# A change to a kernel

A Trainium2 kernel in raw Bass for eight cores. Each change is traced through the code before it is run; then its result is given, and at the end why.

## The inputs

The reference program's inputs, by name, type and shape, before any split over the cores:

~~~text
L0_attn_x: float32 [16, 2048, 1024]
L0_attn_past_kv: float32 [16, 64, 64]
L0_attn_W_qkv: float32 [1024, 3072]
L0_attn_gn_weight: float32 [16]
L0_attn_gn_bias: float32 [16]
L0_ffn_Wq: float32 [1024, 2560]
L0_ffn_Wkv: float32 [1024, 5120]
L0_ffn_Ws: float32 [1024, 40]
L0_ffn_Wd: float32 [1024, 40]
L0_ffn_Wo: float32 [64, 5120]
~~~

## The kernel

This version passes the check below. Parts that the changes do not touch are left out, as marked.

~~~python
import numpy as np
import ml_dtypes
import concourse.bass as bass
import concourse.mybir as mybir
from concourse.alu_op_type import AluOpType as OP
from concourse.bass_utils import run_bass_kernel_spmd
from contextlib import ExitStack
F32 = mybir.dt.float32
BF16 = mybir.dt.bfloat16
AF = mybir.ActivationFunctionType
AX = mybir.AxisListType
NB = 2
T = 2048
C = 1024
NT = 16
NCT = 8
NH = 16
NP = 8
EF = 5
NPF = 4
NPAIR = 8
EPS = 1e-5
MARGIN = 1.01
SEMS = (
    "c0", "const", "pkvz", "pkvd", "pkv", "mbz", "wsd", "whl", "wlow", "dg0", "dg1",
    "xl0", "xl1", "xl2", "bs", "lst", "lnl", "rstd", "nrm", "th0", "th1", "tl0", "tl1",
    "wB0", "wB1", "pj", "qk", "vv", "qg", "kt", "kd", "st", "sm", "um", "rec", "mb", "ro", "re", "rs", "rst0", "rst1",
    "gnv", "gnr", "gna", "gnw", "rrl", "tm", "xb", "x1", "xst0", "xst1", "xst2", "hic", "lo", "lge", "gc", "gat",
    "wF0", "wF1", "wF2", "gt", "ac", "su", "qt0", "qt1", "sq", "mx", "gm", "ga", "gd", "bc", "vo",
    "sg", "ex", "pv", "rl", "oe", "wo", "zp", "ze", "xr0", "xr1", "yv", "yo0", "yo1",
)
def make_consts():
    c = {}
    c["c_identb"] = np.eye(128, dtype=np.float32).astype(ml_dtypes.bfloat16)
    gamma = 1.0 - 2.0 ** (-5.0 - np.arange(NH, dtype=np.float64))
    s = np.arange(128, dtype=np.float64)
    dm = np.zeros((128, NH, 128), np.float64)
    for h in range(NH):
        diff = s[None, :] - s[:, None]
        dm[:, h, :] = np.where(diff >= 0, np.power(gamma[h], np.maximum(diff, 0.0)), 0.0)
    c["c_dmask"] = dm.reshape(128, NH * 128).astype(np.float32)
    gq = np.zeros((128, NP, 128), np.float64)
    g128 = np.zeros((128, NP), np.float64)
    for p in range(NP):
        for hh in range(2):
            gq[64 * hh:64 * hh + 64, p, :] = np.power(gamma[2 * p + hh], s + 1.0)[None, :]
            g128[64 * hh:64 * hh + 64, p] = gamma[2 * p + hh] ** 128
    c["c_gq"] = gq.reshape(128, NP * 128).astype(np.float32)
    c["c_g128"] = g128.astype(np.float32)
    c["c_kdec"] = np.power(gamma[None, :], 127.0 - s[:, None]).astype(np.float32)
    c["c_mean"] = np.full((128, 128), 1.0 / 128.0, np.float32)
    e2 = np.zeros((128, 2), np.float32)
    e2[0:64, 0] = 1.0
    e2[64:128, 1] = 1.0
    c["c_e2"] = e2.astype(ml_dtypes.bfloat16)
    two = np.zeros((2, 130), np.float32)
    two[:, 0:128] = 1.0
    two[0, 128] = -1.0
    two[1, 129] = -1.0
    c["c_two"] = two
    cc = np.zeros((128, 8), np.float32)
    cc[:, 0] = EPS
    cc[:, 1] = 1e-30
    cc[:, 2] = np.log(0.125 * MARGIN)
    cc[:, 3:8] = np.arange(5)[None, :]
    c["c_cols"] = cc
    return c
def run(S):
    def step(name, i):
        next(S[name][i], None)
    def rest(name, i):
        for _ in S[name][i]:
            pass
# ... lines 74 to 80 left out
    for q in range(2 * NP):
        for i, ch in enumerate("rdrdrddrdrrddrrddrddrd"):
            if ch == "r":
                step("ret", q)
            elif q + 1 < 2 * NP:
                step("qkv", q + 1)
            else:
                step("proj", 0)
            if q < NP:
# ... lines 90 to 135 left out
def build():
    nc = bass.Bass("TRN2", target_bir_lowering=False)
    d = {}
    d["x"] = nc.dram_tensor("x", [NB, T, C], F32, kind="ExternalInput").ap()
    d["Wqkv"] = nc.dram_tensor("Wqkv", [C, 3 * C], F32, kind="ExternalInput").ap()
    d["pkv"] = nc.dram_tensor("pkv", [NP, 128, 64], F32, kind="ExternalInput").ap()
    d["gnw"] = nc.dram_tensor("gnw", [NH], F32, kind="ExternalInput").ap()
    d["gnb"] = nc.dram_tensor("gnb", [NH], F32, kind="ExternalInput").ap()
    d["Wq"] = nc.dram_tensor("Wq", [C, 2560], F32, kind="ExternalInput").ap()
    d["Wkv"] = nc.dram_tensor("Wkv", [C, 5120], F32, kind="ExternalInput").ap()
    d["Wswd"] = nc.dram_tensor("Wswd", [C, 80], F32, kind="ExternalInput").ap()
    d["Wo"] = nc.dram_tensor("Wo", [320, 1024], F32, kind="ExternalInput").ap()
    for k, v in make_consts().items():
        dt = BF16 if v.dtype == ml_dtypes.bfloat16 else F32
        d[k] = nc.dram_tensor(k, list(v.shape), dt, kind="ExternalInput").ap()
    d["y"] = nc.dram_tensor("y", [NB, T, C], F32, kind="ExternalOutput").ap()
    x1d = nc.dram_tensor("x1d", [NB, T, C], F32).ap()
    rd = nc.dram_tensor("rd", [NB, T, C], BF16).ap()
    with ExitStack() as top:
        def sb(st, name, shape, dt):
            return st.enter_context(nc.sbuf_tensor(name, shape, dt))
        identb = sb(top, "identb", [128, 128], BF16)
        g128 = sb(top, "g128", [128, NP], F32)
        kdec = sb(top, "kdec", [128, NH], F32)
        meanm = sb(top, "meanm", [128, 128], F32)
        e2 = sb(top, "e2", [128, 2], BF16)
        two = sb(top, "two", [2, 130], F32)
        cols = sb(top, "cols", [128, 8], F32)
        gnwB = sb(top, "gnwB", [128, NH], F32)
        gnbB = sb(top, "gnbB", [128, NH], F32)
        whi = sb(top, "whi", [128, 8 * 80], BF16)
        wlo = sb(top, "wlo", [128, 8 * 80], BF16)
        gates_f = [sb(top, f"gatesf{i}", [128, NT * 80], F32) for i in range(2)]
        wsdf = gates_f[1]
        mask_b = [sb(top, f"maskb{i}", [128, NT * 80], BF16) for i in range(2)]
        mv = sb(top, "mv", [128, 2 * NT], F32)
        lnv = sb(top, "lnv", [128, NT], F32)
        rstd = sb(top, "rstd", [128, NT], F32)
        st12 = sb(top, "st12", [128, 12], F32)
        gnst = sb(top, "gnst", [128, 32 * 6], F32)
        gnc = sb(top, "gnc", [128, 48], F32)
        nm = sb(top, "nm", [2, 16], F32)
        bias = sb(top, "bias", [128, 4], F32)
        rl = sb(top, "rl", [128, 8], F32)
        sq = sb(top, "sq", [128, 512], BF16)
        acc = [sb(top, f"acc{i}", [128, 256], F32) for i in range(2)]
        qs = [sb(top, f"qs{i}", [128, 512], BF16) for i in range(2)]
        xn = [sb(top, f"xn{i}", [128, NCT * T], BF16) for i in range(2)]
        wF = [sb(top, f"wF{i}", [128, 8 * 640], BF16) for i in range(2)]
        with ExitStack() as p4:
# ... lines 186 to 188 left out
            prod = [sb(p4, f"prod{i}", [128, 1280], BF16) for i in range(3)]
            wF.append(sb(p4, "wF2", [128, 8 * 640], BF16))
            qT.append(sb(p4, "qT1", [128, T], BF16))
            kT.append(sb(p4, "kT1", [128, T], BF16))
            va.append(sb(p4, "va1", [128, 32 * 65], BF16))
            P = [[sb(p4, f"P{i}{j}", [128, 512], BF16) for j in range(2)] for i in range(4)]
            o_all = sb(p4, "oall", [128, NT * 512], BF16)
            with ExitStack() as p3:
                xs = [sb(p3, f"xs{i}", [128, C], F32) for i in range(3)]
                tmp = sb(p3, "tmp", [128, C], F32)
                hi = [sb(p3, f"hi{i}", [128, C], BF16) for i in range(2)]
                lo = sb(p3, "lo", [128, C], BF16)
                xlT = [sb(p3, f"xlT{i}", [128, C], BF16) for i in range(2)]
                rr = sb(p3, "rr", [128, C], BF16)
                ge = sb(p3, "ge", [128, 320], F32)
                gs = sb(p3, "gs", [128, 320], F32)
                gcnt = sb(p3, "gcnt", [128, 320], F32)
                gcmp = ge
            with ExitStack() as p5:
                wo = sb(p5, "wo", [128, 3 * 1024], BF16)
                x1s = [sb(p5, f"x1s{i}", [128, C], F32) for i in range(2)]
                zprod = [sb(p5, f"zp{i}", [128, 8 * 320], BF16) for i in range(2)]
                zT = [sb(p5, f"zT{i}", [128, 384], BF16) for i in range(2)]
        with ExitStack() as p2:
            qB = [sb(p2, "qB0", [128, T], BF16)]
            kB = [sb(p2, "kB0", [128, T], BF16)]
            vB = [sb(p2, "vB0", [128, T], BF16)]
            wB = [sb(p2, "wB0", [128, 3 * 1024], BF16)]
            dm = [sb(p2, "dm0", [128, 256], F32)]
            gq = [sb(p2, "gq0", [128, 128], F32)]
            wB.append(sb(p2, "wB1", [128, 3 * 1024], BF16))
            kd = sb(p2, "kd", [128, T], BF16)
            sb(p2, "gap", [128, 32], BF16)
            qB.append(sb(p2, "qB1", [128, T], BF16))
            kB.append(sb(p2, "kB1", [128, T], BF16))
            vB.append(sb(p2, "vB1", [128, T], BF16))
            qg = sb(p2, "qg", [128, T], BF16)
            sd = [sb(p2, f"sd{i}", [128, 1024], BF16) for i in range(2)]
            Mf = sb(p2, "Mf", [128, 15 * 64], F32)
            Mb = sb(p2, "Mb", [128, 15 * 128], BF16)
            rst = [sb(p2, f"rst{i}", [128, 512], BF16) for i in range(2)]
            dm.append(sb(p2, "dm1", [128, 256], F32))
            gq.append(sb(p2, "gq1", [128, 128], F32))
            pkvb = sb(p2, "pkvb", [128, NP * 128], BF16)
        PJ = [top.enter_context(nc.psum_tensor(f"PJ{i}", [128, 512], F32)) for i in range(3)]
        RB = top.enter_context(nc.psum_tensor("RB", [128, 512], F32))
        SP_ = [top.enter_context(nc.psum_tensor(f"S{i}", [128, 512], F32)) for i in range(2)]
        SR = [SP_[0], SP_[1], RB]
        with ExitStack() as ps1:
            TPB = ps1.enter_context(nc.psum_tensor("TPB", [128, 2048], BF16))
        with ExitStack() as ps2:
            UP = [ps2.enter_context(nc.psum_tensor(f"U{i}", [128, 512], F32)) for i in range(2)]
        s = {n: top.enter_context(nc.semaphore("s_" + n)) for n in SEMS}
        NCONST = 8
        def hi_landed(eng, n):
            eng.wait_ge(s[f"th{n % 2}"], 16 * (n // 2 + 1))
        def lo_landed(eng, m):
            eng.wait_ge(s[f"tl{m % 2}"], 16 * (m // 2 + 1))
        def x_landed(eng, n):
            eng.wait_ge(s[f"xl{n % 3}"], 16 * (n // 3 + 1))
        def x1_stored(eng, last):
            for k in range(3):
                count = sum(1 for n in range(32, last + 1) if n % 3 == k)
                if count:
                    eng.wait_ge(s[f"xst{k}"], 16 * count)
        def retention_over(eng):
            eng.wait_ge(s["re"], 64)
            eng.wait_ge(s["rs"], 64)
            eng.wait_ge(s["rst0"], 16 * 32)
            eng.wait_ge(s["rst1"], 16 * 32)
        def pair_free(eng, A):
            if A == 1:
                retention_over(eng)
            elif A >= 2:
                eng.wait_ge(s["pv"], (A - 1) * 64)
        def row_tile(n):
            return d["x"][n // 16 % 2, n % 16 * 128:(n % 16 + 1) * 128, :]
        def blocks(q):
            if q == 0:
                return [(kind, blk) for blk in range(4) for kind in range(3)]
            return [(kind, blk) for kind in range(3) for blk in range(4)]
        def pj_ring():
            n = 0
            while True:
                yield n + 1, PJ[n % 3]
                n += 1
        def sync_program(sy):
            def load_x(n):
                sy.dma_start(out=xs[n % 3][:, :], in_=row_tile(n)).then_inc(s[f"xl{n % 3}"], 16)
            def decay(q):
                p = q % NP
                sy.dma_start(out=dm[q % 2][:, :], in_=d["c_dmask"][:, p * 256:(p + 1) * 256]).then_inc(s[f"dg{q % 2}"], 16)
                sy.dma_start(out=gq[q % 2][:, :], in_=d["c_gq"][:, p * 128:(p + 1) * 128]).then_inc(s[f"dg{q % 2}"], 16)
            def transpose_hi(n):
                b, t = n // 16 % 2, n % 16
                sy.dma_start_transpose(out=xn[b].ap().rearrange("p (a t) -> p a t", a=NCT)[:, :, t * 128:(t + 1) * 128],
                                       in_=hi[n % 2][:, :]).then_inc(s[f"th{n % 2}"], 16)
            def ln1(b):
                for t in range(NT):
                    n = b * 16 + t
                    yield
                    yield
                    sy.wait_ge(s["nrm"], n + 1)
                    if n + 3 < 34:
                        load_x(n + 3)
                    transpose_hi(n)
                    yield
            def qkv(q):
                yield
            def ret(q):
                def store(g):
                    k = q * 4 + g
                    sy.wait_ge(s["re"], k + 1)
                    sy.dma_start(out=rd[q // NP, g * 512:(g + 1) * 512, q % NP * 128:(q % NP + 1) * 128].rearrange(
                        "(c t) j -> t c j", c=4), in_=rst[k % 2].ap().rearrange("p (c j) -> p c j", c=4)).then_inc(
                            s[f"rst{k % 2}"], 16)
# ... lines 305 to 324 left out
            def load_r(m):
                sy.dma_start(out=rr[:, :], in_=rd[m // 16, m % 16 * 128:(m % 16 + 1) * 128, :]).then_inc(s["rrl"], 16)
            def gn(b):
                if b:
                    sy.wait_ge(s["tm"], 16 * b)
                sy.wait_ge(s["rst0"], 16 * 16 * (b + 1))
                sy.wait_ge(s["rst1"], 16 * 16 * (b + 1))
                load_r(b * 16)
                yield
            def prep(b):
                for t in range(NT):
# ... lines 336 to 339 left out
                    if n + 2 < 64:
                        sy.wait_ge(s["nrm"], n)
                        x1_stored(sy, n - 1)
                        load_x(n + 2)
                    if t + 1 < NT:
# ... lines 345 to 359 left out
            def proj(A):
                p = A % NPF
                for k in range(48):
                    if k % 4 == 1 and 5 <= k <= 33:
# ... lines 364 to 369 left out
                        sy.dma_start_transpose(
                            out=(kT if kind else qT)[p % 2][:, w * 512:(w + 1) * 512].rearrange("p (a t) -> p a t", a=4),
                            in_=qs[v % 2][:, :]).then_inc(s[f"qt{v % 2}"], 16)
                    yield
                    yield
            def att(A):
                yield
            def out(b):
                def store_y(t):
                    sy.wait_ge(s["yv"], (b * 16 + t + 1) * 2)
                    sy.dma_start(out=d["y"][b, t * 128:(t + 1) * 128, :], in_=x1s[t % 2][:, :]).then_inc(
                        s[f"yo{t % 2}"], 16)
                x1_stored(sy, 63)
                sy.wait_ge(s["lo"], 32)
                for i in range(NT + 2):
                    if i >= 2:
                        store_y(i - 2)
                    if i < NT:
                        if b or i >= 2:
                            sy.wait_ge(s[f"yo{i % 2}"], 16 * (b * 8 + i // 2))
                        sy.dma_start(out=x1s[i % 2][:, :], in_=x1d[b, i * 128:(i + 1) * 128, :]).then_inc(
                            s[f"xr{i % 2}"], 16)
                    yield
            sy.dma_start(out=cols[:, :], in_=d["c_cols"]).then_inc(s["c0"], 16)
            for n in range(3):
                load_x(n)
            for t_, key in ((identb, "c_identb"), (g128, "c_g128"), (kdec, "c_kdec"), (meanm, "c_mean"), (e2, "c_e2"),
                            (two, "c_two")):
                sy.dma_start(out=t_[:, :], in_=d[key]).then_inc(s["const"], 16)
# ... lines 399 to 401 left out
            run({"ln1": [ln1(b) for b in range(NB)], "qkv": [qkv(q) for q in range(2 * NP)],
                 "ret": [ret(q) for q in range(2 * NP)], "gn": [gn(b) for b in range(NB)],
                 "prep": [prep(b) for b in range(NB)], "proj": [proj(A) for A in range(NPAIR)],
                 "att": [att(A) for A in range(NPAIR)], "out": [out(b) for b in range(NB)]})
            sy.wait_ge(s["yo0"], 16 * 8 * NB)
            sy.wait_ge(s["yo1"], 16 * 8 * NB)
        def gpsimd_program(g):
            def weights_b(q):
                p = q % NP
                for kind in range(3):
                    g.dma_start(out=wB[q % 2][:, kind * 1024:(kind + 1) * 1024].rearrange("p (a j) -> p a j", a=8),
                                in_=d["Wqkv"].rearrange("(a p) j -> p a j", p=128)[
                                    :, :, kind * C + p * 128:kind * C + (p + 1) * 128]).then_inc(s[f"wB{q % 2}"], 16)
            def weights_f(i):
                p, kind = i // 3 % NPF, i % 3
                w = d["Wq"] if kind == 0 else d["Wkv"]
                c0 = p * 640 + (2560 if kind == 2 else 0)
                g.dma_start(out=wF[kind].ap().rearrange("p (a j) -> p a j", a=8),
                            in_=w.rearrange("(a p) j -> p a j", p=128)[:, :, c0:c0 + 640]).then_inc(s[f"wF{kind}"], 16)
            def ln1(b):
                yield
            def qkv(q):
                if q + 1 < 2 * NP:
                    if q:
                        g.wait_ge(s["vv"], q * 4)
                    weights_b(q + 1)
                yield
# ... lines 429 to 444 left out
            def gn(b):
                yield
            def prep(b):
                def x_plus_bias(m):
                    n = 32 + m
                    x_landed(g, n)
                    x3 = xs[n % 3].ap().rearrange("p (h j) -> p h j", h=NH)
                    g.tensor_tensor(out=x3, in0=x3, in1=gnc[:, 32:48].unsqueeze(2).to_broadcast([128, NH, 64]),
                                    op=OP.add).then_inc(s["xb"], 1)
# ... lines 454 to 474 left out
            def proj(A):
                p = A % NPF
                def expert_sum(c):
                    gc = A * 24 + c
                    u, half = c // 2, c % 2
                    kind, w = u // 4, u % 4
                    v = A * 8 + u
                    pr = prod[gc % 3].ap().rearrange("p (k e h j) -> p k e h j", k=2, e=EF, h=2)
                    a4, b4 = (z.ap().rearrange("p (k h j) -> p k h j", k=2, h=2) for z in acc)
                    g.wait_ge(s["gt"], A * 96 + 4 * c + 4)
                    if gc:
                        g.wait_ge(s["su"], gc)
                    g.tensor_tensor(out=a4, in0=pr[:, :, 0], in1=pr[:, :, 1], op=OP.add).then_inc(s["ac"], 1)
                    g.tensor_tensor(out=b4, in0=pr[:, :, 2], in1=pr[:, :, 3], op=OP.add).then_inc(s["ac"], 1)
                    g.wait_ge(s["ac"], 3 * gc + 2)
                    g.tensor_tensor(out=a4, in0=a4, in1=b4, op=OP.add).then_inc(s["ac"], 1)
                    g.wait_ge(s["ac"], 3 * gc + 3)
                    if kind < 2:
                        if half == 0 and v >= 2:
                            g.wait_ge(s[f"qt{v % 2}"], 16 * (v // 2))
                        dst = qs[v % 2][:, half * 256:(half + 1) * 256].rearrange("p (k h j) -> p k h j", k=2, h=2)
                    else:
                        if w == 0 and half == 0:
                            pair_free(g, A)
                        k0 = w * 4 + half * 2
                        dst = va[p % 2].ap().rearrange("p (k h j) -> p k h j", h=2, j=65)[:, k0:k0 + 2, :, 0:64]
                    g.tensor_tensor(out=dst, in0=a4, in1=pr[:, :, 4], op=OP.add).then_inc(s["su"], 1)
                if A == NPF:
                    x1_stored(g, 63)
                    g.wait_ge(s["lo"], 32)
                    for c in range(3):
                        n = 128 if c < 2 else 64
                        g.dma_start(out=wo[0:n, c * 1024:(c + 1) * 1024],
                                    in_=d["Wo"][c * 128:c * 128 + n, :]).then_inc(s["wo"], 16)
                for k in range(48):
                    i = A * 3 + k // 16
                    if k % 16 == 0 and i + 2 < 3 * NPAIR:
                        if i:
                            g.wait_ge(s["gt"], 32 * i)
                        else:
                            g.wait_ge(s["um"], 32)
                            g.wait_ge(s["vv"], 64)
                        weights_f(i + 2)
                    if k % 2 == 0 and k:
                        expert_sum(k // 2 - 1)
                    yield
                    yield
                expert_sum(23)
            def att(A):
                yield
            def out(b):
                yield
# ... lines 527 to 537 left out
        def tensor_program(te):
            n_pj = [0]
            filled = {}
            holder = [None, None, None]
            def bank(signal):
                k = n_pj[0] % 3
                if holder[k] is not None:
                    te.wait_ge(s[holder[k][0]], holder[k][1])
                n_pj[0] += 1
                filled[signal] = filled.get(signal, 0) + 1
                holder[k] = (signal, filled[signal])
                return PJ[k]
            def ln1(b):
                yield
            def qkv(q):
# ... lines 553 to 557 left out
                for kind, blk in blocks(q):
# ... lines 559 to 561 left out
                    if kind < 2:
                        ps = bank("qk")
                        for a in range(NCT):
                            mm = te.matmul(ps[:, :], w[:, kind * 1024 + a * 128:kind * 1024 + (a + 1) * 128],
                                           x_[:, a * T + blk * 512:a * T + (blk + 1) * 512], start=(a == 0),
                                           stop=(a == NCT - 1))
                        mm.then_inc(s["pj"], 1)
                    else:
                        ps = bank("vv")
                        for c in range(4):
                            t = blk * 4 + c
                            for a in range(NCT):
                                mm = te.matmul(ps[:, c * 128:(c + 1) * 128], x_[:, a * T + t * 128:a * T + (t + 1) * 128],
                                               w[:, 2048 + a * 128:2048 + (a + 1) * 128], start=(a == 0),
                                               stop=(a == NCT - 1))
                        mm.then_inc(s["pj"], 1)
                    yield
            def ret(q):
                p = q % NP
                qb, kb, vb = qB[q % 2], kB[q % 2], vB[q % 2]
                def scores(g):
                    if q * 4 + g:
                        te.wait_ge(s["sm"], (q * 4 + g) * 2)
                    for c in range(4):
                        t0 = (g * 4 + c) * 128
                        for hh in range(2):
                            mm = te.matmul(SP_[hh][:, c * 128:(c + 1) * 128], kb[hh * 64:hh * 64 + 64, t0:t0 + 128],
                                           qb[hh * 64:hh * 64 + 64, t0:t0 + 128], start=True, stop=True)
                    mm.then_inc(s["st"], 1)
                def outputs(g):
                    te.wait_ge(s["sm"], (q * 4 + g + 1) * 2)
                    te.wait_ge(s["qg"], q * 4 + g + 1)
                    te.wait_ge(s["mb"], q * 4 + (2 if g < 2 else 4))
                    te.wait_ge(s["re"], q * 4 + g)
                    for c4 in range(4):
                        c = g * 4 + c4
                        o0 = c4 * 128
                        te.matmul(RB[:, o0:o0 + 128], qb[:, c * 128:(c + 1) * 128], pkvb[:, p * 128:(p + 1) * 128],
                                  start=True, stop=False)
                        if c:
                            te.matmul(RB[:, o0:o0 + 128], qg[:, c * 128:(c + 1) * 128],
                                      Mb[:, (c - 1) * 128:c * 128], start=False, stop=False)
                        for hh in range(2):
                            mm = te.matmul(RB[:, o0 + hh * 64:o0 + hh * 64 + 64],
                                           sd[g % 2][:, hh * 512 + c4 * 128:hh * 512 + (c4 + 1) * 128],
                                           vb[:, c * 128 + hh * 64:c * 128 + hh * 64 + 64], start=False,
                                           stop=(hh == 1))
                    mm.then_inc(s["ro"], 1)
                te.wait_ge(s["qk"], q * 8 + 8)
                if q == 0:
# ... lines 612 to 623 left out
                for u in range(2):
                    te.wait_ge(s["kd"], (q * 2 + u + 1) * 2)
                    for c in range(u * 8, min(u * 8 + 8, 15)):
                        for hh in range(2):
                            mm = te.matmul(UP[u][hh * 64:hh * 64 + 64, (c % 8) * 64:(c % 8 + 1) * 64],
                                           kd[:, c * 128 + hh * 64:c * 128 + hh * 64 + 64],
                                           vb[:, c * 128 + hh * 64:c * 128 + hh * 64 + 64], start=True, stop=True,
                                           tile_position=((0, 64) if hh else None))
                    mm.then_inc(s["um"], 1)
                yield
                scores(1)
# ... lines 635 to 642 left out
            def gn(b):
                yield
                te.wait_ge(s["gnv"], b * 5 + 3)
                te.matmul(bank("gnr")[:, 0:2], meanm[:, :], gnc[:, 0:2], start=True, stop=True).then_inc(s["pj"], 1)
                yield
            def prep(b):
                def logits(t):
# ... lines 650 to 653 left out
                    lo_landed(te, m)
                    ps = bank("lge")
                    for a in range(NCT):
                        xh = xn[b][:, a * T + t * 128:a * T + (t + 1) * 128]
                        te.matmul(ps[:, 0:80], xh, whi[:, a * 80:(a + 1) * 80], start=(a == 0), stop=False)
                        te.matmul(ps[:, 0:80], xh, wlo[:, a * 80:(a + 1) * 80], start=False, stop=False)
                        mm = te.matmul(ps[:, 0:80], xlT[m % 2][:, a * 128:(a + 1) * 128],
                                       whi[:, a * 80:(a + 1) * 80], start=False, stop=(a == NCT - 1))
                    mm.then_inc(s["pj"], 1)
                for t in range(NT + 1):
                    for _ in range(4):
# ... lines 665 to 667 left out
                    yield
                    yield
            def proj(A):
                b = A // NPF
                def half(k, hh):
                    kind, w = k // 16, k // 4 % 4
                    t = w * 4 + k % 4
                    if hh == 0 and k % 16 == 0:
                        te.wait_ge(s[f"wF{kind}"], 16 * (A + 1))
                    ps = bank("gt")
                    for a in range(NCT):
                        mm = te.matmul(ps[:, 0:320], xn[b][:, a * T + t * 128:a * T + (t + 1) * 128],
                                       wF[kind][:, a * 640 + hh * 320:a * 640 + (hh + 1) * 320], start=(a == 0),
                                       stop=(a == NCT - 1))
                    mm.then_inc(s["pj"], 1)
                for k in range(48):
                    half(k, 0)
                    yield
                    half(k, 1)
                    if k % 4 == 1 and 9 <= k <= 37:
                        te.wait_ge(s["sq"], A * 8 + (k - 9) // 4 + 1)
                        te.matmul(bank("mx")[0:2, :], e2[:, :], sq[:, :], start=True, stop=True).then_inc(s["pj"], 1)
                    if k == 41:
                        te.wait_ge(s["gd"], A + 1)
                        te.matmul(bank("bc")[:, 0:2], two[:, 0:128], nm[:, 14:16], start=True,
                                  stop=True).then_inc(s["pj"], 1)
                    yield
            def att(A):
                p = A % NPF
                qt, kt_, v_ = qT[p % 2], kT[p % 2], va[p % 2]
                te.wait_ge(s["qt0"], 64 * (A + 1))
                te.wait_ge(s["qt1"], 64 * (A + 1))
                te.wait_ge(s["su"], (A + 1) * 24)
                te.wait_ge(s["vo"], A + 1)
                if A == 0:
                    te.wait_ge(s["rec"], 240)
                    te.wait_ge(s["sm"], 128)
                    te.wait_ge(s["re"], 64)
                for e in range(66):
                    if e < 64:
                        ib, j = e // 16, e % 16
                        for hh in range(2):
                            si = (A * 64 + e) * 2 + hh
                            if si >= 3:
                                te.wait_ge(s["ex"], si - 2)
                            te.matmul(SR[si % 3][:, :], kt_[hh * 64:hh * 64 + 64, j * 128:(j + 1) * 128],
                                      qt[hh * 64:hh * 64 + 64, ib * 512:(ib + 1) * 512], start=True,
                                      stop=True).then_inc(s["sg"], 1)
                    if e >= 2:
                        f = e - 2
                        ib, j = f // 16, f % 16
                        te.wait_ge(s["ex"], (A * 64 + f) * 2 + 2)
                        if j == 0 and A * 4 + ib:
                            te.wait_ge(s["oe"], (A * 4 + ib) * 2)
                        for hh in range(2):
                            for i4 in range(4):
                                mm = te.matmul(UP[hh][:, i4 * 65:(i4 + 1) * 65],
                                               P[f % 4][hh][:, i4 * 128:(i4 + 1) * 128],
                                               v_[:, (j * 2 + hh) * 65:(j * 2 + hh + 1) * 65],
                                               start=(j == 0 and i4 == 0), stop=(j == 15 and i4 == 3))
                        mm.then_inc(s["pv"], 1)
                    yield
            def out(b):
                te.wait_ge(s["wo"], 48)
                for i in range(NT + 2):
                    if i >= 2:
                        te.wait_ge(s["ze"], b * 16 + i - 1)
                        for half in range(2):
                            ps = bank("yv")
                            for c in range(3):
                                n = 128 if c < 2 else 64
                                mm = te.matmul(ps[:, :], zT[i % 2][0:n, c * 128:(c + 1) * 128],
                                               wo[0:n, c * 1024 + half * 512:c * 1024 + (half + 1) * 512], start=(c == 0),
                                               stop=(c == 2))
                            mm.then_inc(s["pj"], 1)
                    if 1 <= i <= NT:
                        te.wait_ge(s["zp"], b * 16 + i)
                        ps = bank("ze")
                        for c in range(3):
                            n = 128 if c < 2 else 64
                            for h in range(8):
                                mm = te.matmul(ps[0:n, c * 128:(c + 1) * 128],
                                               zprod[(i - 1) % 2][:, h * 320 + c * 128:h * 320 + c * 128 + n],
                                               identb[:, :], start=(h == 0), stop=(h == 7))
                        mm.then_inc(s["pj"], 1)
                    yield
            run({"ln1": [ln1(b) for b in range(NB)], "qkv": [qkv(q) for q in range(2 * NP)],
                 "ret": [ret(q) for q in range(2 * NP)], "gn": [gn(b) for b in range(NB)],
                 "prep": [prep(b) for b in range(NB)], "proj": [proj(A) for A in range(NPAIR)],
                 "att": [att(A) for A in range(NPAIR)], "out": [out(b) for b in range(NB)]})
        def vector_program(v):
            ring = pj_ring()
            n_gc = [0]
            def own():
                n_gc[0] += 1
                v.wait_ge(s["gc"], n_gc[0])
            def stats(n, t):
                x_ = xs[n % 3]
                if n:
                    v.wait_ge(s["lst"], n)
                for half in range(2):
                    ins = v.bn_stats(out=st12[:, half * 6:(half + 1) * 6], in_=x_[:, half * 512:(half + 1) * 512])
                ins.then_inc(s["bs"], 1)
                v.wait_ge(s["bs"], n + 1)
                v.bn_aggr(out=mv[:, 2 * t:2 * t + 2], in_=st12[:, :]).then_inc(s["lst"], 1)
# ... lines 773 to 788 left out
            def qkv(q):
                for kind, blk in blocks(q):
                    next(ring)
                    yield
            def ret(q):
                p = q % NP
                def scores(g):
                    v.wait_ge(s["st"], q * 4 + g + 1)
                    if q * 4 + g >= 2:
                        v.wait_ge(s["ro"], q * 4 + g - 1)
                    for hh in range(2):
                        v.tensor_tensor(out=sd[g % 2][:, hh * 512:(hh + 1) * 512].rearrange("p (c t) -> p c t", c=4),
                                        in0=SP_[hh].ap().rearrange("p (c t) -> p c t", c=4),
                                        in1=dm[q % 2][:, hh * 128:(hh + 1) * 128].unsqueeze(1).to_broadcast([128, 4, 128]),
                                        op=OP.mult).then_inc(s["sm"], 1)
                def out_stats(g):
                    v.wait_ge(s["re"], q * 4 + g + 1)
                    v.bn_stats(out=gnst[:, (p * 4 + g) * 6:(p * 4 + g + 1) * 6], in_=rst[g % 2][:, :]).then_inc(s["rs"], 1)
# ... lines 807 to 823 left out
                for c in range(15):
# ... lines 825 to 827 left out
                    if c == 0:
                        v.tensor_copy(out=Mf[:, 0:64], in_=u_).then_inc(s["rec"], 1)
                    else:
                        v.wait_ge(s["rec"], q * 15 + c)
                        v.scalar_tensor_tensor(out=Mf[:, c * 64:(c + 1) * 64], in0=Mf[:, (c - 1) * 64:c * 64],
# ... lines 833 to 850 left out
            def gn(b):
# ... lines 852 to 862 left out
                n, ps = next(ring)
                v.wait_ge(s["pj"], n)
                v.tensor_copy(out=gnc[:, 4:6], in_=ps[:, 0:2]).then_inc(s["gnr"], 1)
                v.wait_ge(s["gnr"], b + 1)
# ... lines 867 to 879 left out
            def gates(b, w):
                def part(buf, lo_, dl):
                    return buf.ap().rearrange("p (g e) -> p g e", e=EF)[:, :, lo_:lo_ + EF - dl]
                v.wait_ge(s["lge"], (b * 4 + w + 1) * 4)
                v.tensor_scalar(out=ge[:, :], in0=ge[:, :], scalar1=1.0, scalar2=None, op0=OP.add).then_inc(s["gc"], 1)
                own()
                v.reciprocal(out=gs[:, :], in_=ge[:, :])
                v.tensor_copy(out=gcnt.ap().rearrange("p (g e) -> p g e", e=EF),
                              in_=cols[:, 3:8].unsqueeze(1).to_broadcast([128, 64, EF])).then_inc(s["gc"], 1)
                own()
                yield
                for dl in range(1, EF):
                    v.tensor_tensor(out=part(gcmp, 0, dl), in0=part(gs, dl, dl), in1=part(gs, 0, dl),
                                    op=OP.is_gt).then_inc(s["gc"], 1)
# ... lines 894 to 899 left out
                    own()
                    if dl < EF - 1:
                        yield
                v.tensor_scalar(out=mask_b[b][:, w * 320:(w + 1) * 320], in0=gcnt[:, :], scalar1=3.0, scalar2=None,
# ... lines 904 to 942 left out
            def proj(A):
# ... lines 944 to 951 left out
                for k in range(48):
# ... lines 953 to 955 left out
                    for hh in range(2):
                        n, ps = next(ring)
                        v.wait_ge(s["pj"], n)
                        if hh == 0 and k % 2 == 0 and gc >= 3:
                            v.wait_ge(s["su"], gc - 2)
                        c0 = t * 80 + (40 if kind == 0 else 0) + (2 * p + hh) * EF
                        gate = gates_f[b][:, c0:c0 + EF].unsqueeze(2).to_broadcast([128, EF, 64])
                        v.tensor_tensor(
                            out=prod[gc % 3][:, k % 2 * 640:(k % 2 + 1) * 640].rearrange("p (e j) -> p e j", e=EF)[
                                :, :, hh * 64:hh * 64 + 64],
                            in0=ps[:, 0:320].rearrange("p (e j) -> p e j", e=EF), in1=gate, op=OP.mult).then_inc(s["gt"], 1)
                        if hh == 0:
                            if k == 39:
# ... lines 969 to 972 left out
                    if k % 4 == 1 and 9 <= k <= 37:
                        u = (k - 9) // 4
                        n, ps = next(ring)
                        v.wait_ge(s["pj"], n)
                        v.tensor_reduce(out=nm[:, u:u + 1], in_=ps[0:2, :], axis=AX.X, op=OP.max).then_inc(s["mx"], 1)
                        if u == 7:
                            v.wait_ge(s["mx"], A * 8 + 8)
                            v.tensor_reduce(out=nm[:, 8:10], in_=nm[:, 0:8].rearrange("p (q w) -> p q w", q=2),
                                            axis=AX.X, op=OP.max).then_inc(s["gm"], 1)
# ... lines 982 to 987 left out
            def att(A):
                p = A % NPF
                for e in range(66):
                    if e % 16 == 1 and e > 1:
                        ib = e // 16 - 1
                        v.wait_ge(s["pv"], A * 64 + e - 1)
                        for hh in range(2):
                            v.reciprocal(out=rl[:, hh * 4:hh * 4 + 4],
                                         in_=UP[hh][:, 0:260].rearrange("p (i j) -> p i j", j=65)[:, :, 64]).then_inc(
                                             s["rl"], 1)
                        v.wait_ge(s["rl"], 2 * (A * 4 + ib + 1))
                        o4 = o_all.ap().rearrange("p (t h j) -> p t h j", t=NT, h=8)
                        for hh in range(2):
                            v.tensor_tensor(out=o4[:, ib * 4:ib * 4 + 4, 2 * p + hh, :],
                                            in0=UP[hh][:, 0:260].rearrange("p (i j) -> p i j", j=65)[:, :, 0:64],
                                            in1=rl[:, hh * 4:hh * 4 + 4].unsqueeze(2).to_broadcast([128, 4, 64]),
                                            op=OP.mult).then_inc(s["oe"], 1)
                    yield
            def out(b):
                if b == 0:
                    hi_landed(v, 62)
                    hi_landed(v, 63)
                    lo_landed(v, 30)
                    lo_landed(v, 31)
                    v.wait_ge(s["lge"], 32)
                    v.wait_ge(s["lo"], 32)
                for i in range(NT + 2):
                    if i < NT:
                        v.wait_ge(s["oe"], (b * 16 + 12 + i // 4 + 1) * 2)
                        z4 = zprod[i % 2].ap().rearrange("p (h e j) -> p h e j", h=8, e=EF)
                        o3 = o_all[:, i * 512:(i + 1) * 512].rearrange("p (h j) -> p h j", h=8)
                        m3 = mask_b[b][:, i * 80 + 40:i * 80 + 80].rearrange("p (h e) -> p h e", h=8)
                        v.tensor_tensor(out=z4, in0=o3.unsqueeze(2).to_broadcast([128, 8, EF, 64]),
                                        in1=m3.unsqueeze(3).to_broadcast([128, 8, EF, 64]),
                                        op=OP.mult).then_inc(s["zp"], 1)
                    if i >= 2:
                        t = i - 2
                        v.wait_ge(s[f"xr{t % 2}"], 16 * (b * 8 + t // 2 + 1))
                        for half in range(2):
                            n, ps = next(ring)
                            v.wait_ge(s["pj"], n)
                            v.tensor_tensor(out=x1s[t % 2][:, half * 512:(half + 1) * 512],
                                            in0=x1s[t % 2][:, half * 512:(half + 1) * 512],
                                            in1=ps[:, :], op=OP.add).then_inc(s["yv"], 1)
                    if 1 <= i <= NT:
                        n, ps = next(ring)
                        v.wait_ge(s["pj"], n)
                        z_ = zT[(i - 1) % 2]
                        v.tensor_copy(out=z_[:, 0:256], in_=ps[:, 0:256])
                        v.tensor_copy(out=z_[0:64, 256:384], in_=ps[0:64, 256:384]).then_inc(s["ze"], 1)
                    yield
            run({"ln1": [ln1(b) for b in range(NB)], "qkv": [qkv(q) for q in range(2 * NP)],
# ... lines 1040 to 1042 left out
        def scalar_program(sc):
            ring = pj_ring()
            def inverse_std(n, t):
                sc.wait_ge(s["lst"], n + 1)
                sc.activation(out=lnv[:, t:t + 1], in_=mv[:, 2 * t + 1:2 * t + 2], func=AF.Ln, bias=cols[:, 0:1],
                              scale=1.0).then_inc(s["lnl"], 1)
                sc.wait_ge(s["lnl"], n + 1)
                sc.activation(out=rstd[:, t:t + 1], in_=lnv[:, t:t + 1], func=AF.Exp, scale=-0.5).then_inc(s["rstd"], 1)
            def ln1(b):
                inverse_std(b * 16, 0)
                for t in range(NT):
                    if t + 1 < NT:
                        inverse_std(b * 16 + t + 1, t + 1)
                    yield
                    yield
                    yield
            def qkv(q):
                for kind, blk in blocks(q):
                    n, ps = next(ring)
                    sc.wait_ge(s["pj"], n)
                    sc.copy(out=(qB, kB, vB)[kind][q % 2][:, blk * 512:(blk + 1) * 512],
                            in_=ps[:, :]).then_inc(s["vv" if kind == 2 else "qk"], 1)
                    yield
            def ret(q):
                def evict(g):
                    k = q * 4 + g
                    sc.wait_ge(s["ro"], k + 1)
                    if k >= 2:
                        sc.wait_ge(s["rs"], k - 1)
                        sc.wait_ge(s[f"rst{k % 2}"], 16 * (k // 2))
                    sc.copy(out=rst[k % 2][:, :], in_=RB[:, :]).then_inc(s["re"], 1)
# ... lines 1074 to 1084 left out
                if q:
                    sc.wait_ge(s["ro"], q * 4)
                else:
                    sc.wait_ge(s["mbz"], 1)
                for half in range(2):
                    c0, c1 = half * 8, min(half * 8 + 8, 15)
                    sc.wait_ge(s["rec"], q * 15 + c1)
                    for hh in range(2):
# ... lines 1093 to 1107 left out
            def gn(b):
                yield
                next(ring)
                yield
                sc.wait_ge(s["gnv"], b * 5 + 4)
                sc.activation(out=gnc[:, 7:8], in_=gnc[:, 6:7], func=AF.Ln, bias=cols[:, 0:1],
                              scale=-1.0).then_inc(s["gna"], 1)
                sc.wait_ge(s["gna"], b * 2 + 1)
                sc.activation(out=gnc[:, 8:9], in_=gnc[:, 7:8], func=AF.Exp, scale=-0.5).then_inc(s["gna"], 1)
                yield
            def prep(b):
                for t in range(NT + 1):
# ... lines 1120 to 1131 left out
                    if t:
                        k, ps = next(ring)
                        sc.wait_ge(s["pj"], k)
                        if (t - 1) % 4 == 0:
                            sc.wait_ge(s["gat"], b * 4 + (t - 1) // 4)
# ... lines 1137 to 1140 left out
            def proj(A):
                p = A % NPF
                for k in range(48):
                    next(ring)
                    if k % 4 == 0 and 8 <= k <= 36:
# ... lines 1146 to 1149 left out
                        if z:
                            sc.wait_ge(s["mx"], z)
                        sc.activation(out=sq[:, :], in_=(kT if kind else qT)[p % 2][:, w * 512:(w + 1) * 512],
                                      func=AF.Square).then_inc(s["sq"], 1)
                    if k == 38:
                        sc.wait_ge(s["gm"], 2 * A + 2)
# ... lines 1156 to 1164 left out
                    if k == 41:
                        n, ps = next(ring)
                        sc.wait_ge(s["pj"], n)
                        sc.copy(out=bias[:, 2 * (p % 2):2 * (p % 2) + 2], in_=ps[:, 0:2]).then_inc(s["bc"], 1)
                    yield
            def att(A):
# ... lines 1171 to 1174 left out
                for e in range(66):
                    if e < 64:
                        k = A * 64 + e
                        for hh in range(2):
                            sc.wait_ge(s["sg"], 2 * k + hh + 1)
                            if hh == 0 and k >= 4:
                                sc.wait_ge(s["pv"], k - 3)
                            sc.activation(out=P[e % 4][hh][:, :], in_=SR[(2 * k + hh) % 3][:, :], func=AF.Exp,
                                          bias=bias[:, 2 * (p % 2) + hh:2 * (p % 2) + hh + 1],
                                          scale=0.125).then_inc(s["ex"], 1)
                    yield
            def out(b):
                for i in range(NT + 2):
                    if i >= 2:
                        next(ring)
                        next(ring)
                    if 1 <= i <= NT:
                        next(ring)
                    yield
# ... lines 1194 to 1206 left out
def kernel(L0_attn_x, L0_attn_past_kv, L0_attn_W_qkv, L0_attn_gn_weight,
           L0_attn_gn_bias, L0_ffn_Wq, L0_ffn_Wkv, L0_ffn_Ws, L0_ffn_Wd, L0_ffn_Wo):
    x = np.ascontiguousarray(np.asarray(L0_attn_x, dtype=np.float32))
    ncores = 8
    wo = np.asarray(L0_ffn_Wo, np.float32)
    base = {
        "Wqkv": np.ascontiguousarray(np.asarray(L0_attn_W_qkv, np.float32)),
        "pkv": np.ascontiguousarray(np.asarray(L0_attn_past_kv, np.float32).reshape(NP, 128, 64)),
        "gnw": np.ascontiguousarray(np.asarray(L0_attn_gn_weight, np.float32)),
        "gnb": np.ascontiguousarray(np.asarray(L0_attn_gn_bias, np.float32)),
        "Wq": np.ascontiguousarray(np.asarray(L0_ffn_Wq, np.float32)),
# ... lines 1218 to 1232 left out
~~~

## The check

Each version is built for the chip and then run in the instruction-level simulator with its race detector on. The run must end, and the outputs must be finite and agree with the reference within bounds. A version can fail by a data race, a semaphore race, a deadlock, NaN or inf, wrong values, a read of memory that it has not written, or a refusal by the build. The simulator fills memory that was never written with NaN and refuses most reads of bytes that still belong to an earlier tile.

## Change 1, to the kernel above

~~~diff
--- before.py
+++ after.py
@@ -27,7 +27,7 @@
     "wB0", "wB1", "pj", "qk", "vv", "qg", "kt", "kd", "st", "sm", "um", "rec", "mb", "ro", "re", "rs", "rst0", "rst1",
     "gnv", "gnr", "gna", "gnw", "rrl", "tm", "xb", "x1", "xst0", "xst1", "xst2", "hic", "lo", "lge", "gc", "gat",
     "wF0", "wF1", "wF2", "gt", "ac", "su", "qt0", "qt1", "sq", "mx", "gm", "ga", "gd", "bc", "vo",
-    "sg", "ex", "pv", "rl", "oe", "wo", "zp", "ze", "xr0", "xr1", "yv", "yo0", "yo1",
+    "sg", "ex", "pv", "rl", "oe", "wo", "woz", "zp", "ze", "xr0", "xr1", "yv", "yo0", "yo1",
 )
 def make_consts():
     c = {}
@@ -49,7 +49,7 @@
     c["c_g128"] = g128.astype(np.float32)
     c["c_kdec"] = np.power(gamma[None, :], 127.0 - s[:, None]).astype(np.float32)
     c["c_mean"] = np.full((128, 128), 1.0 / 128.0, np.float32)
-    e2 = np.zeros((128, 2), np.float32)
+    e2 = np.zeros((128, 128), np.float32)
     e2[0:64, 0] = 1.0
     e2[64:128, 1] = 1.0
     c["c_e2"] = e2.astype(ml_dtypes.bfloat16)
@@ -158,7 +158,7 @@
         g128 = sb(top, "g128", [128, NP], F32)
         kdec = sb(top, "kdec", [128, NH], F32)
         meanm = sb(top, "meanm", [128, 128], F32)
-        e2 = sb(top, "e2", [128, 2], BF16)
+        e2 = sb(top, "e2", [128, 128], BF16)
         two = sb(top, "two", [2, 130], F32)
         cols = sb(top, "cols", [128, 8], F32)
         gnwB = sb(top, "gnwB", [128, NH], F32)
@@ -207,7 +207,7 @@
             with ExitStack() as p5:
                 wo = sb(p5, "wo", [128, 3 * 1024], BF16)
                 x1s = [sb(p5, f"x1s{i}", [128, C], F32) for i in range(2)]
-                zprod = [sb(p5, f"zp{i}", [128, 8 * 320], BF16) for i in range(2)]
+                zprod = [sb(p5, f"zp{i}", [128, 8 * 320 + 64], BF16) for i in range(2)]
                 zT = [sb(p5, f"zT{i}", [128, 384], BF16) for i in range(2)]
         with ExitStack() as p2:
             qB = [sb(p2, "qB0", [128, T], BF16)]
@@ -686,7 +686,7 @@
                     half(k, 1)
                     if k % 4 == 1 and 9 <= k <= 37:
                         te.wait_ge(s["sq"], A * 8 + (k - 9) // 4 + 1)
-                        te.matmul(bank("mx")[0:2, :], e2[:, :], sq[:, :], start=True, stop=True).then_inc(s["pj"], 1)
+                        te.matmul(bank("mx")[:, :], e2[:, :], sq[:, :], start=True, stop=True).then_inc(s["pj"], 1)
                     if k == 41:
                         te.wait_ge(s["gd"], A + 1)
                         te.matmul(bank("bc")[:, 0:2], two[:, 0:128], nm[:, 14:16], start=True,
@@ -729,25 +729,24 @@
                     yield
             def out(b):
                 te.wait_ge(s["wo"], 48)
+                te.wait_ge(s["woz"], 1)
                 for i in range(NT + 2):
                     if i >= 2:
                         te.wait_ge(s["ze"], b * 16 + i - 1)
                         for half in range(2):
                             ps = bank("yv")
                             for c in range(3):
-                                n = 128 if c < 2 else 64
-                                mm = te.matmul(ps[:, :], zT[i % 2][0:n, c * 128:(c + 1) * 128],
-                                               wo[0:n, c * 1024 + half * 512:c * 1024 + (half + 1) * 512], start=(c == 0),
+                                mm = te.matmul(ps[:, :], zT[i % 2][:, c * 128:(c + 1) * 128],
+                                               wo[:, c * 1024 + half * 512:c * 1024 + (half + 1) * 512], start=(c == 0),
                                                stop=(c == 2))
                             mm.then_inc(s["pj"], 1)
                     if 1 <= i <= NT:
                         te.wait_ge(s["zp"], b * 16 + i)
                         ps = bank("ze")
                         for c in range(3):
-                            n = 128 if c < 2 else 64
                             for h in range(8):
-                                mm = te.matmul(ps[0:n, c * 128:(c + 1) * 128],
-                                               zprod[(i - 1) % 2][:, h * 320 + c * 128:h * 320 + c * 128 + n],
+                                mm = te.matmul(ps[:, c * 128:(c + 1) * 128],
+                                               zprod[(i - 1) % 2][:, h * 320 + c * 128:h * 320 + (c + 1) * 128],
                                                identb[:, :], start=(h == 0), stop=(h == 7))
                         mm.then_inc(s["pj"], 1)
                     yield
@@ -1011,10 +1010,15 @@
                     lo_landed(v, 31)
                     v.wait_ge(s["lge"], 32)
                     v.wait_ge(s["lo"], 32)
+                    x1_stored(v, 63)
+                    v.memset(wo[64:128, 2 * 1024:3 * 1024], 0.0).then_inc(s["woz"], 1)
+                    for i in range(2):
+                        v.memset(zT[i][64:128, 256:384], 0.0)
+                        v.memset(zprod[i][:, 2560:2624], 0.0)
                 for i in range(NT + 2):
                     if i < NT:
                         v.wait_ge(s["oe"], (b * 16 + 12 + i // 4 + 1) * 2)
-                        z4 = zprod[i % 2].ap().rearrange("p (h e j) -> p h e j", h=8, e=EF)
+                        z4 = zprod[i % 2][:, 0:2560].rearrange("p (h e j) -> p h e j", h=8, e=EF)
                         o3 = o_all[:, i * 512:(i + 1) * 512].rearrange("p (h j) -> p h j", h=8)
                         m3 = mask_b[b][:, i * 80 + 40:i * 80 + 80].rearrange("p (h e) -> p h e", h=8)
                         v.tensor_tensor(out=z4, in0=o3.unsqueeze(2).to_broadcast([128, 8, EF, 64]),
~~~

### Trace

1. The hunks in order.
 - `SEMS` gains "woz".
 - `c_e2` and SBUF `e2` widen from [128, 2] to [128, 128] BF16.
 - `zp0` and `zp1` widen from 2560 to 2624 columns, moving `zp1`, `zT0` and `zT1` up.
 - The "mx" matmul writes all 128 partitions of its PJ bank.
 - TensorE `out` waits on `woz`, and its chunk c=2 matmuls use 128 rows and columns instead of 64.
 - VectorE `out(0)` gains `x1_stored(v, 63)` and five memsets (one on `wo`, two on `zT`, two on `zprod`), and `z4` becomes a slice.

2. `woz`: the only increment is on the `wo` memset, inside `if b == 0`, so the value goes 0 to 1 and stays. `te.wait_ge(s["woz"], 1)` is met by that one increment in `out(0)` and holds at once in `out(1)`. No clear is printed. One more name leaves the list below the 256 semaphores on the core, of which some are reserved.

3. Space, in bytes per partition.
 - Top level with the new `e2`: 1800 through `gnbB`, 2560 for whi/wlo, 10240 gates, 5120 masks, 1072 for mv to gnc, 112 for nm, bias and rl, 1024 `sq`, 4096 acc and qs, 65536 `xn`, 20480 `wF`. The small items from mv are mv 128, lnv 64, rstd 64, st12 48, gnst 768, gnc 192, which make 1264, not 1072. Corrected, the top level is 112232.
 - p4: the left-out lines 186 to 188 must hold the first `qT`, `kT` and `va`. Taking them at the size of their second copies (12352), p4 to `wF2` is 12352 + 7680 + 10240 = 30272. In p2, the buffers up to and including `gap` also total 30272, which supports that size. Then 12352 + 8192 + 16384 brings p4 to 67200.
 - p3 adds 12288 + 4096 + 4096 + 2048 + 4096 + 2048 + 3840 = 32512. p5 is 6144 + 8192 + 10496 + 1536 = 26368, smaller than p3. p2, at 64064, is smaller than p4.
 - The peak is 112232 + 67200 + 32512 = 211944, or about 212000 if items are rounded to 32 bytes. The Trainium skill's SBUF page gives 224 KiB less 16 KiB of descriptor scratch, so about 208 KiB. About 1 KB stays free, on the printed numbers.

4. Overlay of p5 on p3, offsets from their common base. p3: xs0 0, xs1 4096, xs2 8192, tmp 12288, hi0 16384, hi1 18432, lo 20480, xlT0 22528, xlT1 24576 to 26624. p5: wo 0, x1s0 6144, x1s1 10240, zp0 14336 to 19584, zp1 19584 to 24832, zT0 to 25600, zT1 to 26368. Does the shift reach a buffer that no wait covers? The end, 26368, is still inside xlT1; `rr` and `ge` are untouched.

5. The `wo` memset covers columns 2048 to 3072, bytes 4096 to 6144, which is xs1, on partitions 64 to 127. Could an x1 store still be reading xs1? `x1_stored(v, 63)` asks for 11, 10 and 11 DMAs on xst0, xst1 and xst2, all 32 stores of tiles 32 to 63, each at its full multiple of 16. The preceding `v.wait_ge(s["lo"], 32)` covers the compute on the last tile. These are the two conditions placed before the `wo` DMAs in `proj(NPF)`. Part of `prep` is left out, so the engine that increments `lo` is not visible.

6. The same memset against the `wo` DMAs. For c=2, `n` is 64, so the DMA writes `wo[0:64, 2048:3072]`. Chunks 0 and 1 write columns 0 to 2047. The memset's partitions 64 to 127 share no byte with them, and TensorE waits for both `wo` at 48 and `woz` at 1.

7. The `zT` memsets cover `[64:128, 256:384]` of both tiles, within xlT1. Last use of xlT1 is logits of m=31. `lo_landed(v, 31)` covers its DMA write, and `lge` at 32 covers the evicted logits, hence the TensorE reads. The increment of `lge` is in left-out lines; VectorE's `gates` counts it four tiles per window, giving 32 in all.

8. The `zprod` memsets: zp0's tail is bytes 19456 to 19584, in hi1, closed by `hi_landed(v, 63)` with `lo` at 32. zp1's tail is 24704 to 24832, in xlT1, closed as in step 7.

9. The `zT` and `zprod` memsets carry no increment. Can TensorE read before them? At i=1, TensorE waits `zp` at 1, which comes from a VectorE tensor_tensor issued after all five memsets. `zT` reads wait on `ze`, also later. The skill's PSUM page calls the VectorE queue strict FIFO, with engine-attached increments firing at completion, so the later increment comes after the memsets. No VectorE instruction reads the memset bytes, so the same-engine read-after-write hazard does not arise.

10. Transpose bounds. For c=2, h=7 the read is 2240 + 256 = 2496 to 2624, the exact new width. For c=2, h=0 it is 256 to 384, so columns 320 to 383 belong to head 1. They were written by the same tensor_tensor over columns 0 to 2559, so they are finite. This surplus lands in `ps[64:128, 256:384]`. Does it reach the result? VectorE copies only `ps[0:64, 256:384]`, and `z_[:, 0:256]` uses chunks 0 and 1, so it does not.

11. Output matmul at c=2: `zT` rows 64 to 127 are zero and nothing overwrites them, since the copy targets `z_[0:64, 256:384]`. `wo` rows 64 to 127 are zero. The extra products are 0 × 0 on every tile, i=2, i=9 and i=17, and in both batches.

12. PSUM: each `start=(h == 0)` clears bits on the bank, but the preceding chunk's eight matmuls have already finished accumulating in program order. Widening chunk 2 to all quadrants affects only closed groups. The "mx" output is 128 × 512 fp32, one bank. Rows 0 and 1 hold the same sums as before, the others are zero; the reader takes `ps[0:2, :]`. The `e2` DMA copies the whole tile from a DRAM tensor shaped from `v.shape`.

13. Deadlock: VectorE's memsets come before its first `oe` wait in `out(0)` and need only prep and store completions. Its next VectorE step depends on TensorE only through earlier pieces in the same `run` order. TensorE stops at the same `out(0)` step, so the wait points from TensorE to VectorE with no return edge visible. `run` is partly left out; sync's `out(0)` and gpsimd's `proj(4)` already need the same stores.

14. Legality: the memset starts at partition 64 on SBUF bf16, with plain column ranges. `zprod[i % 2][:, 0:2560].rearrange` splits 8 × 5 × 64 = 2560 exactly. Matmul operands have 128 partitions and at most 128 stationary columns.

15. Weighing: no fault follows from the printed lines. The riskiest new access is the `wo` memset over xs1, closed by `x1_stored(v, 63)` with `lo` at 32; the tight space sum comes next, with about 1 KB to spare. The forecast is that the version passes.

Verdict before the run: it passes the check (chance of passing: 90 in 100).

### Result

The version passed the check. It also gave the right result on a Trainium2 chip.

## Why change 1 passed

A near version failed with a data race:

~~~text
RaceCondition: Serialization hazard (Pool instruction with Q7 core 4 writing SBUF partitions 64-79 then Pool instruction with Q7 core 0 writing SBUF partitions 64-79): the earlier instruction is Pool instruction #614 and engine Pool is only synchronized with Pool instructions through #613 when the current instruction issues; two Q7 cores both reading, or both writing, the same 16 SBUF partitions at the same time can corrupt data and hang the Pool engine (seen on trn2 hardware). Make the Pool engine wait for the earlier instruction's completion before it issues the current one.
Earlier instruction:
[cut]
~~~

From that version to this one:

~~~diff
--- before.py
+++ after.py
@@ -503,5 +503,4 @@
                     x1_stored(g, 63)
                     g.wait_ge(s["lo"], 32)
-                    g.memset(wo[64:128, 2 * 1024:3 * 1024], 0.0).then_inc(s["woz"], 1)
                     for c in range(3):
                         n = 128 if c < 2 else 64
@@ -1012,4 +1011,6 @@
                     v.wait_ge(s["lge"], 32)
                     v.wait_ge(s["lo"], 32)
+                    x1_stored(v, 63)
+                    v.memset(wo[64:128, 2 * 1024:3 * 1024], 0.0).then_inc(s["woz"], 1)
                     for i in range(2):
                         v.memset(zT[i][64:128, 256:384], 0.0)
~~~

The riskiest new write is the zero fill of `wo[64:128, 2 * 1024:3 * 1024]`, which lies over `xs[1]`. Two things keep it right: `x1_stored(v, 63)` with `v.wait_ge(s["lo"], 32)` before it, and its being a `v.memset`.

The near version issued the same fill as `g.memset`. The message supplies the rule: two Pool instructions whose different Q7 cores write the same 16 partitions need a wait for the earlier one's completion. Cores are counted from the operand's start partition, so in the fill starting at 64 core 0 takes 64-79. The earlier instruction, #614, has core 4 there, so it starts at partition 0 (64 - 4 × 16). It is likely the last add of `expert_sum(23)` in the preceding `proj`; the cut message does not name it. The waits before the fill, `x1_stored(g, 63)` and `lo`, count x1 stores and `lo`, while that add increments `su`; Pool was synchronized only through #613.

Hunk 1 removes the Pool fill. Hunk 2 puts it on VectorE with its own `x1_stored`, and `te.wait_ge(s["woz"], 1)` still orders the matmuls after it. The printed Pool compute operands then all start at partition 0, giving each core the same partitions.

The trace in hindsight. Steps 5 and 6 decided it: the fill waits for 11, 10 and 11 stores and shares no byte with the 64-row `wo` DMA. The recount agrees: 112232, 67200, 32512 and 211944 bytes against about 212,800, leaving about 900, and 2624 columns reached at h=7. Step 3's 1072 was corrected there to 1264.

The gap is that no step asks why the fill is on VectorE rather than Pool, the point that failed the near version; step 14 checks only its start partition, dtype and column ranges. Steps 3, 5, 7 and 13 rest partly on left-out lines. The pass settles their doubts for the simulator: the space fits, the overlay waits suffice and nothing deadlocks. The chip run gave the right result.

To carry over. When a fill or other compute instruction with a nonzero start partition is placed on Pool, count its Q7 cores from that start and check for a completion wait on the Pool instruction before it that touches the same partitions. When the fill moves to another engine, check that its buffer-reuse waits move with it.
